# A change to a kernel

A Trainium2 kernel in raw Bass. Each change is traced through the code before it is run; then its result is given, and at the end why.

## The inputs

From the reference program:

~~~python
kernel_name = 'mk_early_fusion_d1_tok_img512_r4_073b1d'
~~~

The reference program's inputs, by name, type and shape:

~~~text
x: float32 [16, 3, 176, 208]
txt: float32 [16, 128, 128]
L0_tok_W: float32 [128, 768]
L0_tok_b: float32 [128]
L0_tok_cls_token: float32 [1, 1, 128]
L0_tok_pos_emb: float32 [1, 144, 1]
L0_attn_in_w: float32 [512, 128]
L0_attn_in_b: float32 [512]
L0_attn_conv_w: float32 [256, 1, 4]
L0_attn_conv_b: float32 [256]
L0_attn_xp_w: float32 [288, 256]
L0_attn_xp_b: float32 [288]
L0_attn_dt_w: float32 [256, 256]
L0_attn_dt_b: float32 [256]
L0_attn_A_log: float32 [256, 16]
L0_attn_D_skip: float32 [256]
L0_attn_out_w: float32 [128, 256]
L0_attn_out_b: float32 [128]
L0_attn_ln_g: float32 [128]
L0_attn_ln_b: float32 [128]
L0_ffn_Wr: float32 [128, 8]
L0_ffn_W1: float32 [8, 128, 512]
L0_ffn_b1: float32 [8, 512]
L0_ffn_W2: float32 [8, 512, 128]
L0_ffn_b2: float32 [8, 128]
~~~

## The kernel

This version passes the check below. Parts that the changes do not touch are left out, as marked.

~~~python
from contextlib import ExitStack
import concourse.bass as bass
from concourse import mybir
ALU = mybir.AluOpType
ACT = mybir.ActivationFunctionType
AX = mybir.AxisListType
F32 = mybir.dt.float32
BF16 = mybir.dt.bfloat16
I32 = mybir.dt.int32
P = 128
B = 16
NPATCH = 143
TI = NPATCH + 1
T = TI + 128
KT = 6
NH = 2
NS = 16
KC = 4
E = 8
FT = 4
CAP = 1024
CHUNK = 512
LOG_FLOOR = -13.815510557964274
LOG_EPS_HALF = 9.210340371976184
SERIES_BELOW = 1.0 / 128
NBITS = 30
S_GONE = -104.0
RANGES = [(0, 16, 16), (16, 48, 8), (64, T - 64, 2)]
V_INB, V_CB, V_DTIN, V_DTB, V_D, V_OUTB, V_LNG, V_LNB, V_EPS, V_LE, V_B1 = 0, 4, 6, 8, 10, 12, 13, 14, 15, 16, 17
V_B2 = V_B1 + E * FT
NV = V_B2 + E
def each_batch(eng, body):
    body(0, 0, True)
    body(1, 1, True)
# ... lines 35 to 50 left out
def nothing(*_):
    pass
def build_program(nc, patches, txt, tokw, tok_rows, tok_cols, vecs, inw, convw, xpw, xpb, dtw, alog, outw, wr,
                  w1, w2, ident_c, sel_c, group_c, below_c, mean_c, bits_i, bits_f, out):
    h_save = nc.dram_tensor("h_save", [P, B, T], F32, kind="Internal").ap()
    with ExitStack() as ctx:
        def sb(name, shape, dt=F32):
            return ctx.enter_context(nc.sbuf_tensor(name, shape, dt))
        def sem(name):
            return ctx.enter_context(nc.semaphore(name))
        bank = [ctx.enter_context(nc.psum_tensor(f"bank{i}", [P, 512], F32)) for i in range(8)]
        WORK = 10952
        work = sb("work", [P, WORK])
        xn = sb("xn", [P, B, T])
# ... lines 65 to 67 left out
        bc = sb("bc", [96, B, T], BF16)
        vec = sb("vec", [P, NV])
        hvec = sb("hvec", [P, NV])
        ident = sb("ident", [P, P])
        sel = sb("sel", [96, 32, P], BF16)
# ... lines 73 to 82 left out
        def view(arr, off, *shape, rows=P, dtype=F32):
            size = 1
            for d in shape:
                size *= d
            v = arr[0:rows, off:off + (size if dtype != BF16 else size // 2)]
            if dtype != F32:
                v = v.bitcast(dtype)
            names = "abcd"[:len(shape)]
            return v if len(shape) == 1 else v.rearrange(
                f"p ({' '.join(names)}) -> p {' '.join(names)}", **dict(zip(names, shape)))
# ... lines 93 to 97 left out
            def take(self, *shape, **kw):
                size = 1
                for d in shape:
                    size *= d
                v = view(work, self.off, *shape, **kw)
                self.off += size if kw.get("dtype") != BF16 else size // 2
                assert self.off <= WORK, self.off
                return v
# ... lines 106 to 111 left out
        stage_done = [sem(f"stage{k}_done") for k in range(9)]
        def fence(eng, k):
            eng.drain().then_inc(stage_done[k], 1)
            eng.wait_ge(stage_done[k], 4)
        passed = sem("passed")
        def apart(eng):
            eng.sem_inc(passed, 1)
# ... lines 119 to 127 left out
        EARLY = [(vec[:, :], vecs), (tokw_s, tokw), (tokr_s, tok_rows), (tokc_s, tok_cols), (meanm[:, :], mean_c)]
        LATE = [(ident[:, :], ident_c), (inw_s[:, :], inw), (convw_s[:, :], convw), (xpw_s[:, :, :], xpw),
# ... lines 130 to 226 left out
        SETUP = NH * (KC + 1) + 2
# ... lines 228 to 380 left out
        TILE = max(NH * g * (1 + tl) for _, tl, g in RANGES)
# ... lines 382 to 389 left out
        S = {n: sem(f"scan_{n}") for n in ("bmm", "cmm", "ccopy", "clip", "logsum", "logtail", "decay", "gate", "src",
                                           "inp", "state", "tail", "out", "added")}
        OF = {"pe": ("bmm", "cmm"), "act": ("ccopy", "decay", "gate"), "pool": ("out", "added"),
# ... lines 393 to 396 left out
        LAST = len(RANGES) - 1
# ... lines 398 to 415 left out
            def body(self, buf):
                return self.seg(buf)[:, :, 1:]
# ... lines 418 to 478 left out
            def head(x):
                until(act, "clip", x.k)
                until(act, "state", x.k - 2)
                nc.scalar.activation(x.body(s_a[x.s]), x.body(s_u), ACT.Exp).then_inc(S["decay"], 1)
                until(act, "logtail" if x.carries else "logsum", x.k)
                nc.scalar.activation(x.flat(s_L[x.s]), x.flat(s_L[x.s]), ACT.Tanh, scale=0.5,
                                     bias=vec[:, V_LE:V_LE + 1]).then_inc(S["gate"], 1)
                until(act, "cmm", x.k)
                until(act, "out", x.k - 2)
                nc.scalar.copy(s_c[x.s][:, 0:x.gb * x.tl], bank[2 + x.s][:, 0:x.gb * x.tl]).then_inc(S["ccopy"], 1)
# ... lines 489 to 516 left out
            def head(x):
                until(dve, "decay", x.k - 1)
                until(dve, "logsum", x.k - 1)
                if x.carried:
                    nc.vector.tensor_scalar(x.seg(s_u)[:, :, 0:1], x.carry(carryL).rearrange(
                        "p (s o) -> p s o", o=1), 1.0, None, ALU.mult).then_inc(s_pads, 1)
                for h in range(NH):
                    a = nc.vector.tensor_scalar(x.body_bh(s_u)[:, :, h, :], x.array(dt)[:, :, h, :],
                                                negA[:, h, bass.ds(x.n, 1)], LOG_FLOOR, ALU.mult, ALU.max)
                a.then_inc(S["clip"], 1)
                until(dve, "clip", x.k)
                until(dve, "inp", x.k - 2)
                nc.vector.tensor_tensor_scan(x.flat(s_L[x.s]), x.flat(s_mask), x.flat(s_u), 0.0, ALU.mult,
                                             ALU.add).then_inc(S["logsum"], 1)
                if x.carries:
                    until(dve, "logsum", x.k)
                    nc.vector.tensor_scalar(x.carry(carryL), x.seg(s_L[x.s])[:, :, x.tl:].rearrange(
                        "p s o -> p (s o)"), 1.0, None, ALU.mult).then_inc(S["logtail"], 1)
# ... lines 535 to 567 left out
                nc.gpsimd.tensor_tensor(x.array(xs), x.array(xs), x.body_bh(s_w[x.s]), ALU.add).then_inc(S["added"], 1)
# ... lines 569 to 629 left out
        bigx = xs[:, :, :, :].rearrange("p b h t -> p (b h t)")
        bigd = dt[:, :, :, :].rearrange("p b h t -> p (b h t)")
        bigy = dtx[:, :, :, :].rearrange("p b h t -> p (b h t)")
        lg_mm, lg_ev, lg_moved, rt_in, rt_pe, rt_dve, rt_act, rt_cand, wt_moved, w_in = (
            sem(n) for n in ("lg_mm", "lg_ev", "lg_moved", "rt_in", "rt_pe", "rt_dve", "rt_act", "rt_cand", "wt_moved",
                             "w_in"))
        lg = view(bigy, 0, B, T, rows=E)
        wrow = view(bigy, 0, B * T, rows=32)
        wq = view(bigy, B * T, B * T, rows=32, dtype=BF16)
        wsp = bc[:, :, :].rearrange("p b t -> p (b t)")
        lgr = view(bigx, 0, T)
        prob, flag, pick, ones_t = (view(bigx, T * i, T) for i in (1, 2, 3, 4))
        group, below = view(bigx, T * 5, P), view(bigx, T * 5 + P, P)
        bitI, bitF = view(bigx, T * 5 + 2 * P, NBITS, dtype=I32), view(bigx, T * 5 + 2 * P + 32, NBITS)
        sm = view(bigx, T * 5 + 2 * P + 64, 32)
        smi = sm.bitcast(I32)
        rowv = view(bigx, T * 5 + 2 * P + 96, P, rows=1)
        rowe = view(bigx, T * 5 + 3 * P + 96, E, rows=1)
        rowx = view(bigx, T * 5 + 3 * P + 96 + E, P, rows=1)
        C_MAX, C_NEG, C_SUM, C_INV, C_THR, C_CNT, C_ADD, C_CAND, C_GT, C_EQ, C_PRI, C_NEED = range(12)
        def col(c):
            return sm[:, c:c + 1]
        def coli(c):
            return smi[:, c:c + 1]
# ... lines 654 to 664 left out
        def route_sync(sp):
            sp.wait_ge(lg_ev, B)
            for e in range(E):
                sp.dma_start(lgr[e * B:(e + 1) * B, :], lg[e:e + 1, :, :]).then_inc(lg_moved, 16)
            sp.wait_ge(rt_dve, R_WEIGHTS)
            for e in range(E):
                sp.dma_start(wrow[NS + e:NS + e + 1, :].rearrange("e (b t) -> e b t", b=B),
                             pick[e * B:(e + 1) * B, :]).then_inc(wt_moved, 16)
        R_BITS = 8
        R_WEIGHTS = R_BITS + 3 * NBITS + 11
        def route_pe(pe):
            n = [0]
            def mm(out_, lhsT, rhs, ve, ac=0):
                pe.wait_ge(rt_dve, ve)
                if ac:
                    pe.wait_ge(rt_act, ac)
                n[0] += 1
                nc.tensor.matmul(out_, lhsT, rhs, start=True, stop=True).then_inc(rt_pe, 1)
            pe.wait_ge(rt_in, 16 * 4)
            pe.wait_ge(rt_dve, 2)
            nc.tensor.transpose(bank[4][0:1, 0:P], col(C_MAX), ident[:, :]).then_inc(rt_pe, 1)
            mm(bank[5][:, 0:1], rowx[:, :], ident[0:1, 0:1], 4)
            mm(bank[6][:, 0:1], group, col(C_SUM), 5, 1)
            with pe.Fori(0, NBITS) as i:
                pe.wait_ge(rt_dve, i * 3 + (R_BITS + 1))
                nc.tensor.matmul(bank[7][:, 0:1], group, col(C_CNT), start=True, stop=True).then_inc(rt_pe, 1)
            base = R_BITS + 3 * NBITS
            mm(bank[4][:, 0:1], group, col(C_GT), base + 2)
            mm(bank[5][:, 0:1], below, col(C_EQ), base + 4)
        def route_act(act):
            act.wait_ge(rt_dve, 5)
            nc.scalar.activation(prob, lgr, ACT.Exp, bias=col(C_NEG), accum_out=col(C_SUM)).then_inc(rt_act, 1)
        def route_dve(dve):
            n = [0]
            def did(ins):
                n[0] += 1
                ins.then_inc(rt_dve, 1)
                dve.wait_ge(rt_dve, n[0])
            dve.wait_ge(rt_in, 16 * 4)
            did(nc.vector.memset(ones_t, 1.0))
            dve.wait_ge(lg_moved, 16 * E)
            did(nc.vector.tensor_reduce(col(C_MAX), lgr, AX.X, ALU.max))
            dve.wait_ge(rt_pe, 1)
            did(nc.vector.tensor_reduce(rowe, bank[4][0:1, 0:P].rearrange("p (e b) -> p e b", e=E), AX.X,
                                        ALU.max))
            did(nc.vector.tensor_copy(rowx.rearrange("p (e b) -> p e b", e=E),
                                      rowe.rearrange("p (e o) -> p e o", o=1).to_broadcast([1, E, B])))
            dve.wait_ge(rt_pe, 2)
            did(nc.vector.tensor_scalar(col(C_NEG), bank[5][:, 0:1], -1.0, None, ALU.mult))
            dve.wait_ge(rt_pe, 3)
            did(nc.vector.reciprocal(col(C_INV), bank[6][:, 0:1]))
            did(nc.vector.tensor_scalar(prob, prob, col(C_INV), None, ALU.mult))
            did(nc.vector.memset(coli(C_THR), 0))
            assert n[0] == R_BITS
            with dve.Fori(0, NBITS) as i:
                nc.vector.tensor_tensor(coli(C_CAND), coli(C_THR), bitI[:, bass.ds(i, 1)],
                                        ALU.bitwise_or).then_inc(rt_cand, 1)
                dve.wait_ge(rt_cand, i + 1)
                nc.vector.tensor_scalar(flag, prob, col(C_CAND), None, ALU.is_ge, ALU.add,
                                        accum_out=col(C_CNT)).then_inc(rt_dve, 1)
                dve.wait_ge(rt_pe, i + 4)
                nc.vector.tensor_scalar(coli(C_ADD), bank[7][:, 0:1], float(CAP), bitF[:, bass.ds(i, 1)], ALU.is_ge,
                                        ALU.mult).then_inc(rt_dve, 1)
                dve.wait_ge(rt_dve, i * 3 + (R_BITS + 2))
                nc.vector.tensor_tensor(coli(C_THR), coli(C_THR), coli(C_ADD), ALU.bitwise_or).then_inc(rt_dve, 1)
                dve.wait_ge(rt_dve, i * 3 + (R_BITS + 3))
            n[0] += 3 * NBITS
            did(nc.vector.tensor_scalar(flag, prob, col(C_THR), None, ALU.is_gt))
            did(nc.vector.tensor_reduce(col(C_GT), flag, AX.X, ALU.add))
            did(nc.vector.tensor_scalar(lgr, prob, col(C_THR), None, ALU.is_equal))
            did(nc.vector.tensor_reduce(col(C_EQ), lgr, AX.X, ALU.add))
            did(nc.vector.tensor_tensor_scan(pick, ones_t, lgr, 0.0, ALU.mult, ALU.add))
            dve.wait_ge(rt_pe, 3 + NBITS + 2)
            did(nc.vector.tensor_scalar(pick, pick, bank[5][:, 0:1], bank[4][:, 0:1], ALU.add, ALU.add))
            did(nc.vector.tensor_scalar(pick, pick, float(CAP), None, ALU.is_le))
            did(nc.vector.tensor_tensor(pick, pick, lgr, ALU.mult))
            did(nc.vector.tensor_tensor(pick, pick, flag, ALU.add))
            did(nc.vector.tensor_tensor(pick, pick, prob, ALU.mult))
            did(nc.vector.memset(wrow, 0.0))
            assert n[0] == R_WEIGHTS
            dve.wait_ge(wt_moved, 16 * E)
            did(nc.vector.tensor_copy(wsp[0:32, :], wrow))
            did(nc.vector.tensor_tensor(wrow, wrow, wsp[0:32, :], ALU.subtract))
            did(nc.vector.tensor_copy(wq, wrow))
            did(nc.vector.tensor_copy(wsp[32:64, :], wq))
            did(nc.vector.tensor_tensor(wsp[64:96, :], wrow, wq, ALU.subtract))
        hid = [view(bigx, 2600 + i * FT * CHUNK, FT, CHUNK) for i in range(2)]
        w1_s = view(bigd, 0, E, FT * P)
        w2_s = view(bigd, E * FT * P, E, FT * P)
        part = [view(bigx, 2600 + 2 * FT * CHUNK + s * CHUNK, CHUNK) for s in range(2)]
        M = {n: sem(f"moe_{n}") for n in ("hid", "gelu", "out", "wmm", "oev", "scaled", "added")}
        stored = sem("stored")
        hflat = work[:, 0:B * T]
        xflat = xn[:, :, :].rearrange("p b t -> p (b t)")
        def experts(eng, before, head, tail, after):
            def chunk(c, n):
                before(c, n)
                head(c, n, 0, 0)
                for e in range(E):
                    if e + 1 < E:
                        head(c, n, e + 1, (e + 1) % 2)
                    tail(c, n, e, e % 2)
                after(c, n)
            with eng.Fori(0, B * T // CHUNK) as c:
                chunk(c, CHUNK)
            chunk(B * T // CHUNK, B * T % CHUNK)
        def tokens(arr, c, n):
            return arr[:, bass.ds(c * CHUNK, n)]
        def moe_pe(pe):
            pe.wait_ge(w_in, 32)
            def hidden(c, n, e, s):
                k = c * E + e
                for f in range(FT):
                    pe.wait_ge(M["gelu"], k * FT + (f + 1))
                    nc.tensor.matmul(bank[f][:, 0:n], w1_s[:, bass.ds(e, 1), f * P:(f + 1) * P].rearrange(
                        "p o m -> p (o m)"), tokens(xflat, c, n), start=True, stop=True).then_inc(M["hid"], 1)
            def outputs(c, n, e, s):
                k = c * E + e
                pe.wait_ge(M["scaled"], k + 1)
                nc.tensor.matmul(bank[6 + s][:, 0:n], sel[:, bass.ds(e + NS, 1), :].rearrange("p o m -> p (o m)"),
                                 tokens(wsp, c, n), start=True, stop=True).then_inc(M["wmm"], 1)
                pe.wait_ge(M["oev"], k + 1)
                for f in range(FT):
                    pe.wait_ge(M["gelu"], k * FT + (f + 1 + FT))
                    mm = nc.tensor.matmul(bank[4 + s][:, 0:n], w2_s[:, bass.ds(e, 1), f * P:(f + 1) * P].rearrange(
                        "p o m -> p (o m)"), hid[s][:, f, 0:n], start=(f == 0), stop=(f == FT - 1))
                mm.then_inc(M["out"], 1)
            pe.sem_inc(M["out"], 2)
            experts(pe, nothing, hidden, outputs, nothing)
        def moe_act(act):
            act.sem_inc(M["gelu"], FT)
            act.sem_inc(M["oev"], 2)
            def gelu(c, n, e, s):
                k = c * E + e
                act.wait_ge(M["out"], k + 1)
                for f in range(FT):
                    act.wait_ge(M["hid"], k * FT + (f + 1))
                    nc.scalar.activation(hid[s][:, f, 0:n], bank[f][:, 0:n], ACT.Gelu,
                                         bias=vec[:, bass.ds(e * FT + (V_B1 + f), 1)]).then_inc(M["gelu"], 1)
            def evict(c, n, e, s):
                k = c * E + e
                act.wait_ge(M["out"], k + 3)
                act.wait_ge(M["added"], k + 1)
                nc.scalar.activation(part[s][:, 0:n], bank[4 + s][:, 0:n], ACT.Identity,
                                     bias=vec[:, bass.ds(e + V_B2, 1)]).then_inc(M["oev"], 1)
            experts(act, nothing, gelu, evict, nothing)
        def moe_dve(dve):
            dve.sem_inc(M["scaled"], 2)
            dve.sem_inc(M["added"], 2)
            def add(c, n, e, s):
                k = c * E + e
                dve.wait_ge(M["oev"], k + 3)
                dve.wait_ge(M["wmm"], k + 1)
                nc.vector.tensor_tensor(part[s][:, 0:n], part[s][:, 0:n], bank[6 + s][:, 0:n],
                                        ALU.mult).then_inc(M["scaled"], 1)
                dve.wait_ge(M["scaled"], k + 3)
                dve.wait_ge(M["added"], k + 2)
                nc.vector.tensor_tensor(tokens(hflat, c, n), tokens(hflat, c, n), part[s][:, 0:n],
                                        ALU.add).then_inc(M["added"], 1)
            experts(dve, nothing, nothing, add, nothing)
        def moe_sync(sp):
            def store(c, n):
                sp.wait_ge(M["added"], c * E + (E + 2))
                sp.dma_start(out[:, bass.ds(c * CHUNK, n)], tokens(hflat, c, n)).then_inc(stored, 16)
            with sp.Fori(0, B * T // CHUNK) as c:
                store(c, CHUNK)
            store(B * T // CHUNK, B * T % CHUNK)
            sp.wait_ge(stored, 16 * (B * T // CHUNK + 1))
        @block.sync
        def _(sp):
            tok_sync(sp)
            sp.wait_ge(stage_done[1], 4)
            sp.dma_start(h_save, hT).then_inc(h_saved, 16)
            sp.wait_ge(stage_done[4], 4)
            sp.dma_start(hT, h_save).then_inc(h_back, 16)
            sp.wait_ge(stage_done[7], 4)
            for dst, src in ((group, group_c), (below, below_c), (bitI, bits_i), (bitF, bits_f)):
                sp.dma_start(dst, src).then_inc(rt_in, 16)
            sp.dma_start(w1_s, w1).then_inc(w_in, 16)
            sp.dma_start(w2_s, w2).then_inc(w_in, 16)
            route_sync(sp)
            moe_sync(sp)
        @block.tensor
        def _(pe):
            for k, stage in enumerate((tok_pe, ln_in.pe, conv_pe, steps_pe, scan_pe, gate_pe, ln_blk.pe, ln_moe.pe)):
                stage(pe)
                fence(pe, k)
            logits_pe(pe)
            route_pe(pe)
            fence(pe, 8)
            moe_pe(pe)
        @block.scalar
        def _(act):
            for k, stage in enumerate((tok_act, ln_in.act, conv_act, steps_act, scan_act, gate_act, ln_blk.act,
                                       ln_moe.act)):
                stage(act)
                fence(act, k)
            logits_act(act)
            route_act(act)
            fence(act, 8)
            moe_act(act)
        @block.vector
        def _(dve):
            for k, stage in enumerate((nothing, ln_in.dve, lambda e: (conv_setup_dve(e), conv_dve(e)), steps_dve,
                                       scan_dve, gate_dve, block_dve, ln_moe.dve)):
                stage(dve)
                fence(dve, k)
            route_dve(dve)
            fence(dve, 8)
            moe_dve(dve)
        @block.gpsimd
        def _(pool):
            for k, stage in enumerate((tok_pool, nothing, nothing, steps_pool, lambda e: (e.wait_ge(h_saved, 16), scan_pool(e)),
                                       nothing, nothing, nothing, nothing)):
                stage(pool)
                fence(pool, k)
def kernel(x, txt, L0_tok_W, L0_tok_b, L0_tok_cls_token, L0_tok_pos_emb, L0_attn_in_w, L0_attn_in_b, L0_attn_conv_w,
# ... lines 882 to 889 left out
    def cols(v):
        return np.asarray(v).reshape(-1, P).T
# ... lines 892 to 894 left out
    def const(v):
        return np.full((P, 1), v, f32)
# ... lines 897 to 903 left out
    sel = np.zeros((3, 32, 32, P), f32)
# ... lines 905 to 909 left out
    arrays = {
# ... lines 911 to 915 left out
        "vecs": np.concatenate([
            cols(L0_attn_in_b), cols(L0_attn_conv_b), cols(xpb[2 * NS:]), cols(L0_attn_dt_b), cols(L0_attn_D_skip),
            cols(L0_attn_out_b), cols(L0_attn_ln_g), cols(L0_attn_ln_b), const(1e-5), const(LOG_EPS_HALF),
            cols(L0_ffn_b1), cols(L0_ffn_b2)], axis=1),
# ... lines 920 to 929 left out
        "ident_c": np.eye(P, dtype=f32),
# ... lines 931 to 934 left out
        "bits_i": np.tile(bits, (P, 1)),
        "bits_f": np.tile(bits.astype(f32), (P, 1)),
    }
    nc = bacc.Bacc("TRN2", target_bir_lowering=False, num_devices=1)
    ins, aps = {}, {}
    for name, a in arrays.items():
        ins[name + "_in"] = np.ascontiguousarray(a)
        aps[name] = nc.dram_tensor(name + "_in", a.shape, mybir.dt.from_np(a.dtype), kind="ExternalInput").ap()
    out = nc.dram_tensor("out", (P, B * T), F32, kind="ExternalOutput").ap()
    build_program(nc, **aps, out=out)
    r = run_bass_kernel_spmd(nc, [ins], core_ids=[0])
    return r.results[0]["out"].reshape(P, B, T).transpose(1, 2, 0)
~~~

## The check

Each version is built for the chip and then run in the instruction-level simulator with its race detector on. The run must end, and the outputs must be finite and agree with the reference within bounds. A version can fail by a data race, a semaphore race, a deadlock, NaN or inf, wrong values, a read of memory that it has not written, or a refusal by the build. The simulator fills memory that was never written with NaN and refuses most reads of bytes that still belong to an earlier tile.

## Change 1, to the kernel above

~~~diff
--- before.py
+++ after.py
@@ -19,16 +19,20 @@
 E = 8
 FT = 4
 CAP = 1024
-CHUNK = 512
+UNIT = 512
+UNITS = E * CAP // UNIT
+TPU = UNIT // P
+NG = B * T // UNIT
+SETS = 6
 LOG_FLOOR = -13.815510557964274
 LOG_EPS_HALF = 9.210340371976184
 SERIES_BELOW = 1.0 / 128
+KB = -(-T // P)
 NBITS = 30
 S_GONE = -104.0
 RANGES = [(0, 16, 16), (16, 48, 8), (64, T - 64, 2)]
 V_INB, V_CB, V_DTIN, V_DTB, V_D, V_OUTB, V_LNG, V_LNB, V_EPS, V_LE, V_B1 = 0, 4, 6, 8, 10, 12, 13, 14, 15, 16, 17
-V_B2 = V_B1 + E * FT
-NV = V_B2 + E
+NV = V_B1 + E * FT
 def each_batch(eng, body):
     body(0, 0, True)
     body(1, 1, True)
@@ -51,8 +55,9 @@
 def nothing(*_):
     pass
 def build_program(nc, patches, txt, tokw, tok_rows, tok_cols, vecs, inw, convw, xpw, xpb, dtw, alog, outw, wr,
-                  w1, w2, ident_c, sel_c, group_c, below_c, mean_c, bits_i, bits_f, out):
+                  w1, w2, b2, ident_c, sel_c, group_c, below_c, mean_c, bits_i, bits_f, iota_c, place_c, out):
     h_save = nc.dram_tensor("h_save", [P, B, T], F32, kind="Internal").ap()
+    x_rows = nc.dram_tensor("x_rows", [B * T, P], F32, kind="Internal").ap()
     with ExitStack() as ctx:
         def sb(name, shape, dt=F32):
             return ctx.enter_context(nc.sbuf_tensor(name, shape, dt))
@@ -630,23 +635,41 @@
         bigx = xs[:, :, :, :].rearrange("p b h t -> p (b h t)")
         bigd = dt[:, :, :, :].rearrange("p b h t -> p (b h t)")
         bigy = dtx[:, :, :, :].rearrange("p b h t -> p (b h t)")
-        lg_mm, lg_ev, lg_moved, rt_in, rt_pe, rt_dve, rt_act, rt_cand, wt_moved, w_in = (
-            sem(n) for n in ("lg_mm", "lg_ev", "lg_moved", "rt_in", "rt_pe", "rt_dve", "rt_act", "rt_cand", "wt_moved",
-                             "w_in"))
+        lg_mm, lg_ev, lg_moved, rt_in, rt_pe, rt_dve, rt_act, rt_cand, place_in, b2_in, w_in = (
+            sem(n) for n in ("lg_mm", "lg_ev", "lg_moved", "rt_in", "rt_pe", "rt_dve", "rt_act", "rt_cand",
+                             "place_in", "b2_in", "w_in"))
         lg = view(bigy, 0, B, T, rows=E)
-        wrow = view(bigy, 0, B * T, rows=32)
-        wq = view(bigy, B * T, B * T, rows=32, dtype=BF16)
-        wsp = bc[:, :, :].rearrange("p b t -> p (b t)")
         lgr = view(bigx, 0, T)
         prob, flag, pick, ones_t = (view(bigx, T * i, T) for i in (1, 2, 3, 4))
-        group, below = view(bigx, T * 5, P), view(bigx, T * 5 + P, P)
-        bitI, bitF = view(bigx, T * 5 + 2 * P, NBITS, dtype=I32), view(bigx, T * 5 + 2 * P + 32, NBITS)
-        sm = view(bigx, T * 5 + 2 * P + 64, 32)
+        slotI = view(bigx, T * 5, T, dtype=I32)
+        group, below = view(bigx, T * 6, P), view(bigx, T * 6 + P, P)
+        bitI, bitF = view(bigx, T * 6 + 2 * P, NBITS, dtype=I32), view(bigx, T * 6 + 2 * P + 32, NBITS)
+        sm = view(bigx, T * 6 + 2 * P + 64, 32)
         smi = sm.bitcast(I32)
-        rowv = view(bigx, T * 5 + 2 * P + 96, P, rows=1)
-        rowe = view(bigx, T * 5 + 3 * P + 96, E, rows=1)
-        rowx = view(bigx, T * 5 + 3 * P + 96 + E, P, rows=1)
-        C_MAX, C_NEG, C_SUM, C_INV, C_THR, C_CNT, C_ADD, C_CAND, C_GT, C_EQ, C_PRI, C_NEED = range(12)
+        rowe = view(bigx, T * 6 + 2 * P + 96, E, rows=1)
+        rowx = view(bigx, T * 6 + 2 * P + 96 + E, P, rows=1)
+        C_MAX, C_NEG, C_SUM, C_INV, C_THR, C_CNT, C_ADD, C_CAND, C_GT, C_EQ = range(10)
+        m = Scratch()
+        tin = {"x": m.take(UNIT), "h": m.take(UNIT)}
+        trow = {"x": m.take(TPU, P), "h": m.take(TPU, P)}
+        gath = [m.take(TPU, P), *trow.values()]
+        xe = m.two(UNIT)
+        place = m.take(E, KB * B, SETS, dtype=BF16)
+        tokT = {n: m.take(KB, P) for n in ("lo", "hi", "w")}
+        lowx = m.take(P, dtype=BF16)
+        hot_hi = m.take(KB * B, E, dtype=BF16)
+        found = m.take(P, rows=SETS * E)
+        chosen = m.take(2, CAP // P)
+        idx = m.take(E, CAP // P, dtype=I32)
+        hot_lo = [view(bigy, i * KB * B * P // 2, KB * B, P, dtype=BF16) for i in range(2)]
+        told = [view(bigy, KB * B * P + i * KB * B * SETS * 4, KB * B, SETS, 8, dtype=BF16) for i in range(2)]
+        hid = [view(bigx, 2600 + i * FT * UNIT, FT, UNIT) for i in range(2)]
+        oute = [view(bigx, 2600 + (2 * FT + i) * UNIT, TPU, P) for i in range(2)]
+        weight = view(bigx, 2600 + (2 * FT + 2) * UNIT, E, CAP // P)
+        b2_s = view(xn[:, :, :].rearrange("p b t -> p (b t)"), 0, E, P)
+        w1_s = view(bigd, 0, E, FT * P)
+        w2_s = view(bigd, E * FT * P, E, FT * P)
+        assert CAP // P == 8 and B * T % UNIT == 256
         def col(c):
             return sm[:, c:c + 1]
         def coli(c):
@@ -666,12 +689,48 @@
             sp.wait_ge(lg_ev, B)
             for e in range(E):
                 sp.dma_start(lgr[e * B:(e + 1) * B, :], lg[e:e + 1, :, :]).then_inc(lg_moved, 16)
-            sp.wait_ge(rt_dve, R_WEIGHTS)
-            for e in range(E):
-                sp.dma_start(wrow[NS + e:NS + e + 1, :].rearrange("e (b t) -> e b t", b=B),
-                             pick[e * B:(e + 1) * B, :]).then_inc(wt_moved, 16)
+        NGA = NG + 1
+        EARLY_G = 1
+        t_cp, t_mm, t_ev, t_st = ({n: sem(f"rows_{w}_{n}") for n in "xh"} for w in ("cp", "mm", "ev", "st"))
+        source = {"x": xn[:, :, :].rearrange("p b t -> p (b t)"), "h": work[:, 0:B * T]}
+        target = {"x": x_rows, "h": out}
+        def group_cp(pool, i, n=UNIT):
+            for a in "xh":
+                if not (isinstance(i, int) and i == 0):
+                    pool.wait_ge(t_mm[a], i)
+                    apart(pool)
+                nc.gpsimd.tensor_copy(tin[a][:, 0:n], source[a][:, bass.ds(i * UNIT, n)]).then_inc(t_cp[a], 1)
+        def group_mm(pe, a, i, n=UNIT):
+            pe.wait_ge(t_cp[a], i + 1)
+            if not (isinstance(i, int) and i == 0):
+                pe.wait_ge(t_ev[a], i)
+            bk = bank[2 if a == "x" else 3]
+            for j in range(n // P):
+                t = nc.tensor.transpose(bk[:, j * P:(j + 1) * P], tin[a][:, j * P:(j + 1) * P], ident[:, :])
+            t.then_inc(t_mm[a], 1)
+        def group_ev(act, i, n=UNIT):
+            for a in "xh":
+                act.wait_ge(t_mm[a], i + 1)
+                if not (isinstance(i, int) and i == 0):
+                    act.wait_ge(t_st[a], 16 * i)
+                bk = bank[2 if a == "x" else 3]
+                nc.scalar.copy(trow[a][:, 0:n // P, :], bk[:, 0:n].rearrange("p (j c) -> p j c", c=P)).then_inc(
+                    t_ev[a], 1)
+        def group_store(sp, i, n=UNIT):
+            for a in "xh":
+                sp.wait_ge(t_ev[a], i + 1)
+                sp.dma_start(target[a][bass.ds(i * UNIT, n), :].rearrange("(j p) c -> p j c", p=P),
+                             trow[a][:, 0:n // P, :]).then_inc(t_st[a], 16)
+        def rows_pool(pool):
+            with pool.Fori(0, NG) as i:
+                group_cp(pool, i)
+            group_cp(pool, NG, B * T - NG * UNIT)
+        def rows_sync(sp):
+            with sp.Fori(0, NG) as i:
+                group_store(sp, i)
+            group_store(sp, NG, B * T - NG * UNIT)
         R_BITS = 8
-        R_WEIGHTS = R_BITS + 3 * NBITS + 11
+        R_END = R_BITS + 3 * NBITS
         def route_pe(pe):
             n = [0]
             def mm(out_, lhsT, rhs, ve, ac=0):
@@ -680,27 +739,54 @@
                     pe.wait_ge(rt_act, ac)
                 n[0] += 1
                 nc.tensor.matmul(out_, lhsT, rhs, start=True, stop=True).then_inc(rt_pe, 1)
-            pe.wait_ge(rt_in, 16 * 4)
+            for i in range(EARLY_G):
+                for a in "xh":
+                    group_mm(pe, a, i)
+            pe.wait_ge(rt_in, 16 * 5)
             pe.wait_ge(rt_dve, 2)
             nc.tensor.transpose(bank[4][0:1, 0:P], col(C_MAX), ident[:, :]).then_inc(rt_pe, 1)
             mm(bank[5][:, 0:1], rowx[:, :], ident[0:1, 0:1], 4)
             mm(bank[6][:, 0:1], group, col(C_SUM), 5, 1)
-            with pe.Fori(0, NBITS) as i:
+            def bit(i):
                 pe.wait_ge(rt_dve, i * 3 + (R_BITS + 1))
                 nc.tensor.matmul(bank[7][:, 0:1], group, col(C_CNT), start=True, stop=True).then_inc(rt_pe, 1)
-            base = R_BITS + 3 * NBITS
-            mm(bank[4][:, 0:1], group, col(C_GT), base + 2)
-            mm(bank[5][:, 0:1], below, col(C_EQ), base + 4)
+            pairs = NG - EARLY_G
+            with pe.Fori(0, pairs) as i:
+                bit(i * 2)
+                group_mm(pe, "x", i + EARLY_G)
+                bit(i * 2 + 1)
+                group_mm(pe, "h", i + EARLY_G)
+            bit(pairs * 2)
+            group_mm(pe, "x", NG, B * T - NG * UNIT)
+            bit(pairs * 2 + 1)
+            group_mm(pe, "h", NG, B * T - NG * UNIT)
+            with pe.Fori(pairs * 2 + 2, NBITS) as i:
+                bit(i)
+            mm(bank[4][:, 0:1], group, col(C_GT), R_END + 2)
+            mm(bank[5][:, 0:1], below, col(C_EQ), R_END + 4)
+            mm(bank[6][:, 0:1], below, col(C_CNT), R_END + 10)
+            for j, (src, ve) in enumerate(((prob, R_END + 10), (pick, R_END + 15), (flag, R_END + 17))):
+                pe.wait_ge(rt_dve, ve)
+                for k in range(KB):
+                    w = min(P, T - k * P)
+                    t = nc.tensor.transpose(bank[j][0:w, k * P:(k + 1) * P], src[:, k * P:k * P + w], ident[:, :])
+                t.then_inc(rt_pe, 1)
+        RT_SLOTS = 3 + NBITS + 3
         def route_act(act):
+            for i in range(EARLY_G):
+                group_ev(act, i)
             act.wait_ge(rt_dve, 5)
             nc.scalar.activation(prob, lgr, ACT.Exp, bias=col(C_NEG), accum_out=col(C_SUM)).then_inc(rt_act, 1)
+            with act.Fori(EARLY_G, NG) as i:
+                group_ev(act, i)
+            group_ev(act, NG, B * T - NG * UNIT)
         def route_dve(dve):
             n = [0]
             def did(ins):
                 n[0] += 1
                 ins.then_inc(rt_dve, 1)
                 dve.wait_ge(rt_dve, n[0])
-            dve.wait_ge(rt_in, 16 * 4)
+            dve.wait_ge(rt_in, 16 * 5)
             did(nc.vector.memset(ones_t, 1.0))
             dve.wait_ge(lg_moved, 16 * E)
             did(nc.vector.tensor_reduce(col(C_MAX), lgr, AX.X, ALU.max))
@@ -739,97 +825,211 @@
             did(nc.vector.tensor_scalar(pick, pick, float(CAP), None, ALU.is_le))
             did(nc.vector.tensor_tensor(pick, pick, lgr, ALU.mult))
             did(nc.vector.tensor_tensor(pick, pick, flag, ALU.add))
-            did(nc.vector.tensor_tensor(pick, pick, prob, ALU.mult))
-            did(nc.vector.memset(wrow, 0.0))
-            assert n[0] == R_WEIGHTS
-            dve.wait_ge(wt_moved, 16 * E)
-            did(nc.vector.tensor_copy(wsp[0:32, :], wrow))
-            did(nc.vector.tensor_tensor(wrow, wrow, wsp[0:32, :], ALU.subtract))
-            did(nc.vector.tensor_copy(wq, wrow))
-            did(nc.vector.tensor_copy(wsp[32:64, :], wq))
-            did(nc.vector.tensor_tensor(wsp[64:96, :], wrow, wq, ALU.subtract))
-        hid = [view(bigx, 2600 + i * FT * CHUNK, FT, CHUNK) for i in range(2)]
-        w1_s = view(bigd, 0, E, FT * P)
-        w2_s = view(bigd, E * FT * P, E, FT * P)
-        part = [view(bigx, 2600 + 2 * FT * CHUNK + s * CHUNK, CHUNK) for s in range(2)]
-        M = {n: sem(f"moe_{n}") for n in ("hid", "gelu", "out", "wmm", "oev", "scaled", "added")}
-        stored = sem("stored")
-        hflat = work[:, 0:B * T]
-        xflat = xn[:, :, :].rearrange("p b t -> p (b t)")
-        def experts(eng, before, head, tail, after):
-            def chunk(c, n):
-                before(c, n)
-                head(c, n, 0, 0)
-                for e in range(E):
-                    if e + 1 < E:
-                        head(c, n, e + 1, (e + 1) % 2)
-                    tail(c, n, e, e % 2)
-                after(c, n)
-            with eng.Fori(0, B * T // CHUNK) as c:
-                chunk(c, CHUNK)
-            chunk(B * T // CHUNK, B * T % CHUNK)
-        def tokens(arr, c, n):
-            return arr[:, bass.ds(c * CHUNK, n)]
+            did(nc.vector.tensor_reduce(col(C_CNT), pick, AX.X, ALU.add))
+            did(nc.vector.tensor_tensor_scan(flag, ones_t, pick, 0.0, ALU.mult, ALU.add))
+            did(nc.vector.scalar_tensor_tensor(flag, pick, -2.0 * CAP, flag, ALU.mult, ALU.add))
+            dve.wait_ge(rt_pe, RT_SLOTS)
+            did(nc.vector.tensor_scalar(slotI, flag, bank[6][:, 0:1], 2.0 * CAP - 1, ALU.add, ALU.add))
+            did(nc.vector.tensor_scalar(lgr.bitcast(I32), slotI, P - 1, None, ALU.bitwise_and))
+            did(nc.vector.tensor_copy(pick, lgr.bitcast(I32)))
+            did(nc.vector.tensor_scalar(slotI, slotI, 7, None, ALU.logical_shift_right))
+            did(nc.vector.tensor_copy(flag, slotI))
+            assert n[0] == R_END + 17
+            for a in tokT.values():
+                did(nc.vector.memset(a[:, KB - 1, :], 0.0))
+            w = T - (KB - 1) * P
+            for j, a in enumerate((tokT["w"], tokT["lo"], tokT["hi"])):
+                dve.wait_ge(rt_pe, RT_SLOTS + 1 + j)
+                did(nc.vector.tensor_copy(a[:, 0:KB - 1, :], bank[j][:, 0:(KB - 1) * P].rearrange(
+                    "p (k c) -> p k c", c=P)))
+                did(nc.vector.tensor_copy(a[0:w, KB - 1, :], bank[j][0:w, (KB - 1) * P:KB * P]))
+            dve.wait_ge(place_in, 16)
+            wT = tokT["w"]
+            for i in range(3):
+                for k in range(KB):
+                    ins = nc.vector.tensor_copy(
+                        place[:, :, k * B:(k + 1) * B, 3 + i:4 + i].rearrange("p e b o -> p e (b o)"),
+                        wT[:, k, :].rearrange("p (e b) -> p e b", e=E))
+                did(ins)
+                if i < 2:
+                    for k in range(KB):
+                        part = place[:, :, k * B:(k + 1) * B, 3 + i:4 + i].rearrange("p e b o -> p e (b o)")
+                        ins = nc.vector.tensor_tensor(wT[:, k, :].rearrange("p (e b) -> p e b", e=E),
+                                                      wT[:, k, :].rearrange("p (e b) -> p e b", e=E), part,
+                                                      ALU.subtract)
+                    did(ins)
+        C = {n: sem(f"slot_{n}") for n in ("hi", "lo", "told", "mm", "cp", "tr", "sum", "idx")}
+        M = {n: sem(f"moe_{n}") for n in ("tr", "xe", "hid", "gelu", "out", "bias", "scaled")}
+        gathered, scattered = sem("gathered"), sem("scattered")
+        def hot_dve(dve, e):
+            s = e % 2
+            if e >= 2:
+                dve.wait_ge(C["mm"], e - 1)
+            if e:
+                dve.wait_ge(C["told"], e)
+            def per_tile(a, w):
+                return a[:, :, e * B:(e + 1) * B].rearrange("p k (b o) -> p k b o", o=1).to_broadcast([P, KB, B, w])
+            def over_tiles(w):
+                return lowx[:, 0:w].rearrange("p (k b w) -> p k b w", k=1, b=1).to_broadcast([P, KB, B, w])
+            nc.vector.tensor_tensor(hot_hi.rearrange("p (k b) w -> p k b w", k=KB), per_tile(tokT["hi"], 8),
+                                    over_tiles(8), ALU.is_equal).then_inc(C["hi"], 1)
+            nc.vector.tensor_tensor(hot_lo[s].rearrange("p (k b) w -> p k b w", k=KB), per_tile(tokT["lo"], P),
+                                    over_tiles(P), ALU.is_equal).then_inc(C["lo"], 1)
+            dve.wait_ge(C["hi"], e + 1)
+            nc.vector.tensor_tensor(
+                told[s],
+                hot_hi.rearrange("p t (o w) -> p t o w", o=1).to_broadcast([P, KB * B, SETS, 8]),
+                place[:, e, :, :].rearrange("p t (s o) -> p t s o", o=1).to_broadcast([P, KB * B, SETS, 8]),
+                ALU.mult).then_inc(C["told"], 1)
+        def slots_pe(pe, e):
+            s = e % 2
+            pe.wait_ge(C["lo"], e + 1)
+            pe.wait_ge(C["told"], e + 1)
+            if e:
+                pe.wait_ge(C["sum"], e)
+            for t in range(KB * B):
+                w = P if t < (KB - 1) * B else T - (KB - 1) * P
+                mm = nc.tensor.matmul(bank[7][0:SETS * 8, 0:P],
+                                      told[s][0:w, t, :, :].rearrange("p s w -> p (s w)"), hot_lo[s][0:w, t, :],
+                                      start=(t == 0), stop=(t == KB * B - 1))
+            mm.then_inc(C["mm"], 1)
+        def slots_tr(pe, e):
+            pe.wait_ge(C["cp"], e + 1)
+            nc.tensor.transpose(bank[7][:, P:P + SETS * 8], found, ident[0:SETS * 8, 0:SETS * 8]).then_inc(C["tr"], 1)
+        def slots_act(act, e):
+            act.wait_ge(C["mm"], e + 1)
+            if e:
+                act.wait_ge(C["tr"], e)
+            nc.scalar.copy(found, bank[7][0:SETS * 8, 0:P]).then_inc(C["cp"], 1)
+        def slots_dve(dve, e):
+            dve.wait_ge(C["tr"], e + 1)
+            parts = bank[7][:, P:P + SETS * 8].rearrange("p (v s w) -> p v w s", v=2, s=3)
+            nc.vector.tensor_reduce(chosen, parts, AX.X, ALU.add).then_inc(C["sum"], 1)
+            dve.wait_ge(C["sum"], e + 1)
+            nc.vector.tensor_copy(idx[:, e, :], chosen[:, 0, :]).then_inc(C["idx"], 1)
+            nc.vector.tensor_copy(weight[:, e, :], chosen[:, 1, :]).then_inc(C["idx"], 1)
+            dve.wait_ge(C["idx"], 2 * e + 2)
+        def tile_of(u, j):
+            return u // 2, u % 2 * TPU + j
+        def moe_pool(pool):
+            def gather(u):
+                if u % 2 == 0:
+                    pool.wait_ge(C["idx"], u + 2)
+                if u >= 3:
+                    pool.wait_ge(M["tr"], u - 2)
+                for j in range(TPU):
+                    e, g = tile_of(u, j)
+                    pool.indirect_dma_start(gath[u % 3][:, j, :], None, x_rows, bass.IndirectOffsetOnAxis(
+                        ap=idx[:, e, g:g + 1], axis=0)).then_inc(gathered, 16)
+            def scatter(u):
+                pool.wait_ge(M["scaled"], u + 1)
+                if u % 2 == 0 and u:
+                    pool.wait_ge(scattered, 16 * TPU * u)
+                for j in range(TPU):
+                    e, g = tile_of(u, j)
+                    pool.indirect_dma_start(out, bass.IndirectOffsetOnAxis(ap=idx[:, e, g:g + 1], axis=0),
+                                            oute[u % 2][:, j, :], None, compute_op=ALU.add).then_inc(scattered, 16)
+            pool.wait_ge(t_st["x"], 16 * NGA)
+            pool.wait_ge(t_st["h"], 16 * NGA)
+            gather(0)
+            gather(1)
+            for u in range(UNITS):
+                if u + 2 < UNITS:
+                    gather(u + 2)
+                scatter(u)
+            pool.wait_ge(scattered, 16 * TPU * UNITS)
         def moe_pe(pe):
+            def rows_to_channels(u):
+                pe.wait_ge(gathered, 16 * TPU * (u + 1))
+                if u:
+                    pe.wait_ge(M["xe"], u)
+                for j in range(TPU):
+                    t = nc.tensor.transpose(bank[4][:, j * P:(j + 1) * P], gath[u % 3][:, j, :], ident[:, :])
+                t.then_inc(M["tr"], 1)
+            def hidden(u):
+                pe.wait_ge(M["xe"], u + 1)
+                for f in range(FT):
+                    if u:
+                        pe.wait_ge(M["gelu"], FT * (u - 1) + f + 1)
+                    nc.tensor.matmul(bank[f][:, 0:UNIT], w1_s[:, u // 2, f * P:(f + 1) * P], xe[u % 2], start=True,
+                                     stop=True).then_inc(M["hid"], 1)
+            def outputs(u):
+                if u >= 2:
+                    pe.wait_ge(M["bias"], u - 1)
+                for j in range(TPU):
+                    for f in range(FT):
+                        if j == 0:
+                            pe.wait_ge(M["gelu"], FT * u + f + 1)
+                        mm = nc.tensor.matmul(bank[5 + u % 2][:, j * P:(j + 1) * P],
+                                              hid[u % 2][:, f, j * P:(j + 1) * P],
+                                              w2_s[:, u // 2, f * P:(f + 1) * P], start=(f == 0), stop=(f == FT - 1))
+                mm.then_inc(M["out"], 1)
+            slots_pe(pe, 0)
+            slots_tr(pe, 0)
             pe.wait_ge(w_in, 32)
-            def hidden(c, n, e, s):
-                k = c * E + e
+            rows_to_channels(0)
+            for u in range(UNITS):
+                e = (u + 3) // 2
+                finds = (u % 2 == 1 or u == 0) and e < E
+                hidden(u)
+                if u + 1 < UNITS:
+                    rows_to_channels(u + 1)
+                if finds:
+                    slots_pe(pe, e)
+                    if u == 0:
+                        slots_tr(pe, e)
+                outputs(u)
+                if finds and u:
+                    slots_tr(pe, e)
+        def moe_act(act):
+            def channels(u):
+                act.wait_ge(M["tr"], u + 1)
+                if u >= 2:
+                    act.wait_ge(M["hid"], FT * (u - 1))
+                nc.scalar.copy(xe[u % 2], bank[4][:, 0:UNIT]).then_inc(M["xe"], 1)
+            def gelu(u):
+                if u >= 2:
+                    act.wait_ge(M["out"], u - 1)
                 for f in range(FT):
-                    pe.wait_ge(M["gelu"], k * FT + (f + 1))
-                    nc.tensor.matmul(bank[f][:, 0:n], w1_s[:, bass.ds(e, 1), f * P:(f + 1) * P].rearrange(
-                        "p o m -> p (o m)"), tokens(xflat, c, n), start=True, stop=True).then_inc(M["hid"], 1)
-            def outputs(c, n, e, s):
-                k = c * E + e
-                pe.wait_ge(M["scaled"], k + 1)
-                nc.tensor.matmul(bank[6 + s][:, 0:n], sel[:, bass.ds(e + NS, 1), :].rearrange("p o m -> p (o m)"),
-                                 tokens(wsp, c, n), start=True, stop=True).then_inc(M["wmm"], 1)
-                pe.wait_ge(M["oev"], k + 1)
-                for f in range(FT):
-                    pe.wait_ge(M["gelu"], k * FT + (f + 1 + FT))
-                    mm = nc.tensor.matmul(bank[4 + s][:, 0:n], w2_s[:, bass.ds(e, 1), f * P:(f + 1) * P].rearrange(
-                        "p o m -> p (o m)"), hid[s][:, f, 0:n], start=(f == 0), stop=(f == FT - 1))
-                mm.then_inc(M["out"], 1)
-            pe.sem_inc(M["out"], 2)
-            experts(pe, nothing, hidden, outputs, nothing)
-        def moe_act(act):
-            act.sem_inc(M["gelu"], FT)
-            act.sem_inc(M["oev"], 2)
-            def gelu(c, n, e, s):
-                k = c * E + e
-                act.wait_ge(M["out"], k + 1)
-                for f in range(FT):
-                    act.wait_ge(M["hid"], k * FT + (f + 1))
-                    nc.scalar.activation(hid[s][:, f, 0:n], bank[f][:, 0:n], ACT.Gelu,
-                                         bias=vec[:, bass.ds(e * FT + (V_B1 + f), 1)]).then_inc(M["gelu"], 1)
-            def evict(c, n, e, s):
-                k = c * E + e
-                act.wait_ge(M["out"], k + 3)
-                act.wait_ge(M["added"], k + 1)
-                nc.scalar.activation(part[s][:, 0:n], bank[4 + s][:, 0:n], ACT.Identity,
-                                     bias=vec[:, bass.ds(e + V_B2, 1)]).then_inc(M["oev"], 1)
-            experts(act, nothing, gelu, evict, nothing)
+                    act.wait_ge(M["hid"], FT * u + f + 1)
+                    nc.scalar.activation(hid[u % 2][:, f, :], bank[f][:, 0:UNIT], ACT.Gelu,
+                                         bias=vec[:, V_B1 + u // 2 * FT + f:V_B1 + u // 2 * FT + f + 1]).then_inc(
+                                             M["gelu"], 1)
+            slots_act(act, 0)
+            channels(0)
+            for u in range(UNITS):
+                e = (u + 3) // 2
+                gelu(u)
+                if u + 1 < UNITS:
+                    channels(u + 1)
+                if (u % 2 == 1 or u == 0) and e < E:
+                    slots_act(act, e)
         def moe_dve(dve):
-            dve.sem_inc(M["scaled"], 2)
-            dve.sem_inc(M["added"], 2)
-            def add(c, n, e, s):
-                k = c * E + e
-                dve.wait_ge(M["oev"], k + 3)
-                dve.wait_ge(M["wmm"], k + 1)
-                nc.vector.tensor_tensor(part[s][:, 0:n], part[s][:, 0:n], bank[6 + s][:, 0:n],
-                                        ALU.mult).then_inc(M["scaled"], 1)
-                dve.wait_ge(M["scaled"], k + 3)
-                dve.wait_ge(M["added"], k + 2)
-                nc.vector.tensor_tensor(tokens(hflat, c, n), tokens(hflat, c, n), part[s][:, 0:n],
-                                        ALU.add).then_inc(M["added"], 1)
-            experts(dve, nothing, nothing, add, nothing)
-        def moe_sync(sp):
-            def store(c, n):
-                sp.wait_ge(M["added"], c * E + (E + 2))
-                sp.dma_start(out[:, bass.ds(c * CHUNK, n)], tokens(hflat, c, n)).then_inc(stored, 16)
-            with sp.Fori(0, B * T // CHUNK) as c:
-                store(c, CHUNK)
-            store(B * T // CHUNK, B * T % CHUNK)
-            sp.wait_ge(stored, 16 * (B * T // CHUNK + 1))
+            def weigh(u):
+                dve.wait_ge(M["out"], u + 1)
+                if u >= 2:
+                    dve.wait_ge(scattered, 16 * TPU * (u - 1))
+                nc.vector.tensor_tensor(
+                    oute[u % 2], bank[5 + u % 2][:, 0:UNIT].rearrange("p (j c) -> p j c", c=P),
+                    b2_s[:, u // 2:u // 2 + 1, :].to_broadcast([P, TPU, P]), ALU.add).then_inc(M["bias"], 1)
+                dve.wait_ge(M["bias"], u + 1)
+                for j in range(TPU):
+                    e, g = tile_of(u, j)
+                    ins = nc.vector.tensor_scalar(oute[u % 2][:, j, :], oute[u % 2][:, j, :],
+                                                  weight[:, e, g:g + 1], None, ALU.mult)
+                ins.then_inc(M["scaled"], 1)
+            hot_dve(dve, 0)
+            slots_dve(dve, 0)
+            hot_dve(dve, 1)
+            slots_dve(dve, 1)
+            hot_dve(dve, 2)
+            dve.wait_ge(b2_in, 16)
+            for u in range(UNITS):
+                if u % 2 == 0 and u and u // 2 + 2 < E:
+                    hot_dve(dve, u // 2 + 2)
+                weigh(u)
+                if u % 2 == 1 and (u + 3) // 2 < E:
+                    slots_dve(dve, (u + 3) // 2)
         @block.sync
         def _(sp):
             tok_sync(sp)
@@ -837,13 +1037,18 @@
             sp.dma_start(h_save, hT).then_inc(h_saved, 16)
             sp.wait_ge(stage_done[4], 4)
             sp.dma_start(hT, h_save).then_inc(h_back, 16)
-            sp.wait_ge(stage_done[7], 4)
+            sp.wait_ge(stage_done[6], 4)
             for dst, src in ((group, group_c), (below, below_c), (bitI, bits_i), (bitF, bits_f)):
                 sp.dma_start(dst, src).then_inc(rt_in, 16)
             sp.dma_start(w1_s, w1).then_inc(w_in, 16)
             sp.dma_start(w2_s, w2).then_inc(w_in, 16)
+            sp.wait_ge(stage_done[7], 4)
+            sp.dma_start(lowx, iota_c).then_inc(rt_in, 16)
+            sp.dma_start(place.rearrange("p e t s -> p (e t s)"), place_c).then_inc(place_in, 16)
             route_sync(sp)
-            moe_sync(sp)
+            rows_sync(sp)
+            sp.wait_ge(t_cp["x"], NGA)
+            sp.dma_start(b2_s.rearrange("p e c -> p (e c)"), b2).then_inc(b2_in, 16)
         @block.tensor
         def _(pe):
             for k, stage in enumerate((tok_pe, ln_in.pe, conv_pe, steps_pe, scan_pe, gate_pe, ln_blk.pe, ln_moe.pe)):
@@ -851,7 +1056,6 @@
                 fence(pe, k)
             logits_pe(pe)
             route_pe(pe)
-            fence(pe, 8)
             moe_pe(pe)
         @block.scalar
         def _(act):
@@ -861,7 +1065,6 @@
                 fence(act, k)
             logits_act(act)
             route_act(act)
-            fence(act, 8)
             moe_act(act)
         @block.vector
         def _(dve):
@@ -870,14 +1073,15 @@
                 stage(dve)
                 fence(dve, k)
             route_dve(dve)
-            fence(dve, 8)
             moe_dve(dve)
         @block.gpsimd
         def _(pool):
             for k, stage in enumerate((tok_pool, nothing, nothing, steps_pool, lambda e: (e.wait_ge(h_saved, 16), scan_pool(e)),
-                                       nothing, nothing, nothing, nothing)):
+                                       nothing, nothing, nothing)):
                 stage(pool)
                 fence(pool, k)
+            rows_pool(pool)
+            moe_pool(pool)
 def kernel(x, txt, L0_tok_W, L0_tok_b, L0_tok_cls_token, L0_tok_pos_emb, L0_attn_in_w, L0_attn_in_b, L0_attn_conv_w,
            L0_attn_conv_b, L0_attn_xp_w, L0_attn_xp_b, L0_attn_dt_w, L0_attn_dt_b, L0_attn_A_log, L0_attn_D_skip,
            L0_attn_out_w, L0_attn_out_b, L0_attn_ln_g, L0_attn_ln_b, L0_ffn_Wr, L0_ffn_W1, L0_ffn_b1, L0_ffn_W2,
@@ -907,6 +1111,10 @@
     q = np.arange(P)
     same = q[:, None] // B == q[None] // B
     bits = (1 << np.arange(NBITS - 1, -1, -1)).astype(np.int32)
+    place = np.zeros((P, E, KB, B, SETS), f32)
+    place[..., 0] = q[:, None, None, None]
+    place[..., 1] = T * np.arange(B)
+    place[..., 2] = P * np.arange(KB)[:, None]
     arrays = {
         "patches": patches.transpose(0, 2, 1, 3),
         "txt": np.asarray(txt).transpose(2, 0, 1),
@@ -916,7 +1124,7 @@
         "vecs": np.concatenate([
             cols(L0_attn_in_b), cols(L0_attn_conv_b), cols(xpb[2 * NS:]), cols(L0_attn_dt_b), cols(L0_attn_D_skip),
             cols(L0_attn_out_b), cols(L0_attn_ln_g), cols(L0_attn_ln_b), const(1e-5), const(LOG_EPS_HALF),
-            cols(L0_ffn_b1), cols(L0_ffn_b2)], axis=1),
+            cols(L0_ffn_b1)], axis=1),
         "inw": np.asarray(L0_attn_in_w).T,
         "convw": np.asarray(L0_attn_conv_w).reshape(NH, P, KC).transpose(1, 0, 2).reshape(P, NH * KC),
         "xpw": halves(np.asarray(L0_attn_xp_w).T),
@@ -927,11 +1135,14 @@
         "wr": np.asarray(L0_ffn_Wr),
         "w1": np.asarray(L0_ffn_W1).transpose(1, 0, 2),
         "w2": np.asarray(L0_ffn_W2).reshape(E, FT, P, P).transpose(2, 0, 1, 3).reshape(P, E, FT * P),
+        "b2": np.broadcast_to(np.asarray(L0_ffn_b2).reshape(1, E * P), (P, E * P)),
         "ident_c": np.eye(P, dtype=f32),
         "sel_c": sel.reshape(96, 32, P).astype(ml_dtypes.bfloat16),
         "group_c": same.astype(f32),
         "below_c": (same & (q[:, None] < q[None])).astype(f32),
         "mean_c": np.full((P, P), 1 / P, f32),
+        "iota_c": np.tile(np.arange(P), (P, 1)).astype(ml_dtypes.bfloat16),
+        "place_c": place.reshape(P, -1).astype(ml_dtypes.bfloat16),
         "bits_i": np.tile(bits, (P, 1)),
         "bits_f": np.tile(bits.astype(f32), (P, 1)),
     }
@@ -940,7 +1151,7 @@
     for name, a in arrays.items():
         ins[name + "_in"] = np.ascontiguousarray(a)
         aps[name] = nc.dram_tensor(name + "_in", a.shape, mybir.dt.from_np(a.dtype), kind="ExternalInput").ap()
-    out = nc.dram_tensor("out", (P, B * T), F32, kind="ExternalOutput").ap()
+    out = nc.dram_tensor("out", (B * T, P), F32, kind="ExternalOutput").ap()
     build_program(nc, **aps, out=out)
     r = run_bass_kernel_spmd(nc, [ins], core_ids=[0])
-    return r.results[0]["out"].reshape(P, B, T).transpose(1, 2, 0)
+    return r.results[0]["out"].reshape(B, T, P)
~~~

### Trace

1. The diff, in order.
- Constants: UNIT=512, UNITS=16, TPU=4, NG=8, SETS=6, KB=3; NV loses the b2 columns.
- New DRAM `x_rows`; inputs `b2`, `iota_c`, `place_c`.
- Views: `bigx` re-laid, new `work` scratch, `hot_lo`/`told` in `bigy`, `b2_s` over `xn`.
- New row export: Pool copies, PE transposes into banks 2 and 3, Act copies, SP stores; semaphores `t_cp`, `t_mm`, `t_ev`, `t_st`.
- `route_pe`: groups interleaved with the bits; new transposes into banks 0, 1, 2.
- `route_act` runs `group_ev`; `route_dve` computes slots, `tokT`, `place`.
- Dense experts become gather, compute and scatter-add; semaphores `C`, `M`, `gathered`, `scattered`.
- SP loads route constants and weights after stage 6; fence 8 is removed.
- Host: `place`, `b2`, new output shape.

2. Space. `bigx` holds 16·2·272=8704 words. Route views end at 1632+256+96+8+128=2120, below 2600; `hid` ends at 6696, `oute` at 7720, `weight` at 7784. `bigd` needs 8192. In `bigy`, `hot_lo` ends at 6144 and `told` at 8448. The scratch takes sum to 6352 words (1024+1024+512+1024+1152+1152+64+192+128+16+64). The start offset of `Scratch` is left out; if it is B·T=4352, the end is 10704, under 10952, and the `take` assert guards it.

3. DVE counts. R_END=8+90=98. The `did` calls then run: flag 1, C_GT 2, lgr 3, C_EQ 4, scan 5, three on `pick` 6 to 8, add 9, C_CNT 10, scan 11, scalar_tensor 12, slotI 13, and 14, copy 15, shift 16, copy 17. The PE waits +2, +4, +10, +10, +15, +17 all match. On the PE side `rt_pe` is 3, then 33, 35, 36; RT_SLOTS=36 matches.

4. Group trips. PE sends group 0 early. The loop of 7 trips issues bits 0 to 13 and groups 1 to 7; bits 14 and 15 go with group 8 (256 columns); the last loop covers bits 16 to 29. Pool at i=1 waits `t_mm` ≥ 1. Act at i=1 waits `t_st` ≥ 16, and SP stores i=1 only after `t_ev` ≥ 2, so one store per array is in flight. The end values are `t_mm`=`t_ev`=9 and `t_st`=144=16·NGA. No cycle appears: Act's early eviction precedes the Exp that PE waits for.

5. Do the moved SP loads overwrite live data? They follow `stage_done[6]`, while `ln_moe` still runs. The scratch of that norm is left out, so this is not judged. `b2_s` is written after `t_cp["x"]` ≥ 9 and after `lg_ev` ≥ 16, which close Pool's and the logits' reads of `xn`. Which banks the logits use is also left out, so the early writes to banks 2 and 3 are not judged against them.

6. Slot arithmetic. A picked token gets cum + below − 2048 + 2047 = cum − 1; an unpicked one gets at least 2047, hence hi ≥ 15, which matches none of 0..7. The token index is q + 272b + 128k; 272b = 16·17b with 17b ≤ 255 is exact in bf16. The weight is split into three bf16 parts. The values hold.

7. Who reads banks 0, 1 and 2 when the new transposes write them? The loop is `for j, (src, ve) in enumerate(...)` with `nc.tensor.transpose(bank[j][0:w, k * P:(k + 1) * P], ...)`. For j=2 it waits only `pe.wait_ge(rt_dve, ve)` with ve=98+17=115. Bank 2 last received group 8 of "x", which Act reads with `nc.scalar.copy(trow[a]..., bk[:, 0:n]...)`, columns 0 to 255, announced by `t_ev["x"]`=9.

8. Does anything carry that Act read to PE before j=2? `group_mm(pe, "x", 8)` waits `t_ev["x"]` ≥ 8, the previous group. `group_mm(pe, "h", 8)` waits `t_ev["h"]` ≥ 8, from Act's group 7, before the read in question. Bits 16 to 29 wait only on `rt_dve`. DVE in that span waits on `rt_cand`, `rt_pe` and itself; its only Act-dependent input is the Exp, through PE's `rt_act` ≥ 1, which precedes Act's groups 1 to 8. `place_in` and `rt_in` are SP loads issued before `rows_sync`. Hence no chain passes through `t_ev["x"]`=9.

9. Is the overlap real? Act reads bank 2, all 128 partitions, columns 0:256. PE writes bank 2, partitions 0:128, columns 0:128 and 128:256 for k=0,1. Same bytes, Act against PE. If store 7 is slow, Act is held at `t_st["x"]` ≥ 128 while PE and DVE finish the bits. The old bank-wide separation by fence 8 is gone, and it came after routing anyway. The Trainium skill's PSUM page requires semaphore guarding per bank and quadrant for different engines, so this is an unordered pair.

10. Banks 0 and 1 have no group reader. Bank 3 is next written by `hidden(0)` after `M["xe"]` ≥ 1, which Act posts after its last group, so it closes. Bank 4 reuse follows DVE through `C["told"]`.

11. Expert slots. `slots_pe(e)` waits `C["sum"]` ≥ e before reusing bank 7. `hot_dve(2)` waits `mm` ≥ 1. `gather(4)` needs `idx` ≥ 6 from expert 2, whose matmuls PE issues at u=1; no deadlock. `gath` reuse at u=3 waits `tr` ≥ 1. `trow` becomes a gather target only after `t_st` = 144.

12. Gather semaphore. `gather(0)` and `gather(1)` put eight DMAs in flight on `gathered`, while PE waits 64 for the first four. The skill's DMA page warns that two in-flight DMAs sharing a semaphore can satisfy an earlier count. `scattered` has the same form: DVE at u=2 waits 64 with units 0 and 1 both in flight. This is a second possible fault, met later than bank 2. Whether the simulator orders these on the Pool queue is not shown.

13. Ranking. The missing order between Act's copy of the last "x" group from bank 2 and PE's transposes of `flag` into bank 2 comes first, and no wait on any schedule covers it. The shared `gathered` count follows. The forecast is a data race on PSUM bank 2; the remaining doubt is that Act normally finishes well before the last bits.

Verdict before the run: it fails with a data race (chance of passing: 27 in 100).

### Result

The version failed with a data race.

~~~text
PsumBankConflict: PSUM bank conflict (core 0): PE WRITE(bank2) and the earlier Activation READ(bank2) both use PSUM bank 2, partitions 0-31, and nothing orders them: the earlier instruction is Activation instruction #617 and engine PE is only synchronized with Activation instructions through #616.
Prior Instruction I-2919 : ACT TensorCopy wait:S[rows_st_x]>=128 out=[dt.float32@work_set+5376:[[10952, 128], [1, 256]]] in=[dt.float32@bank2_set:[[512, 128], [1, 256]]]  update:S[rows_ev_x]++1
Current Instruction I-1092 :  PE Matmult wait:S[rt_dve]>=115 out=[dt.float32@bank2_set:[[512, 128], [1, 128]]] in=[dt.float32@ident_set:[[128, 128], [1, 128]], dt.float32@xs_set+544:[[8704, 128], [1, 128]]] start_tensor_calc=True stop_tensor_calc=True is_transpose=True tile_size=(128, 128) tile_position=(0, 0) 
~~~

## Trying a fix

Steps 7 and 8 found it: Activation #617 is the last "x" copy, waiting `rows_st_x` at 128; the Matmult waiting `rt_dve` at 115 is the j=2 transpose. PE lacks `rows_ev_x` at 9. Step 12's shared DMA counts leave order equally open, so they are split by buffer.

~~~diff
--- before.py
+++ after.py
@@ -768,4 +768,6 @@
             for j, (src, ve) in enumerate(((prob, R_END + 10), (pick, R_END + 15), (flag, R_END + 17))):
                 pe.wait_ge(rt_dve, ve)
+                if j == 2:
+                    pe.wait_ge(t_ev["x"], NGA)
                 for k in range(KB):
                     w = min(P, T - k * P)
@@ -861,5 +863,6 @@
         C = {n: sem(f"slot_{n}") for n in ("hi", "lo", "told", "mm", "cp", "tr", "sum", "idx")}
         M = {n: sem(f"moe_{n}") for n in ("tr", "xe", "hid", "gelu", "out", "bias", "scaled")}
-        gathered, scattered = sem("gathered"), sem("scattered")
+        gathered = [sem(f"gathered{i}") for i in range(3)]
+        scattered = [sem(f"scattered{i}") for i in range(2)]
         def hot_dve(dve, e):
             s = e % 2
@@ -921,13 +924,15 @@
                     e, g = tile_of(u, j)
                     pool.indirect_dma_start(gath[u % 3][:, j, :], None, x_rows, bass.IndirectOffsetOnAxis(
-                        ap=idx[:, e, g:g + 1], axis=0)).then_inc(gathered, 16)
+                        ap=idx[:, e, g:g + 1], axis=0)).then_inc(gathered[u % 3], 16)
             def scatter(u):
                 pool.wait_ge(M["scaled"], u + 1)
                 if u % 2 == 0 and u:
-                    pool.wait_ge(scattered, 16 * TPU * u)
+                    for done in scattered:
+                        pool.wait_ge(done, 16 * TPU * (u // 2))
                 for j in range(TPU):
                     e, g = tile_of(u, j)
                     pool.indirect_dma_start(out, bass.IndirectOffsetOnAxis(ap=idx[:, e, g:g + 1], axis=0),
-                                            oute[u % 2][:, j, :], None, compute_op=ALU.add).then_inc(scattered, 16)
+                                            oute[u % 2][:, j, :], None, compute_op=ALU.add).then_inc(
+                                                scattered[u % 2], 16)
             pool.wait_ge(t_st["x"], 16 * NGA)
             pool.wait_ge(t_st["h"], 16 * NGA)
@@ -938,8 +943,9 @@
                     gather(u + 2)
                 scatter(u)
-            pool.wait_ge(scattered, 16 * TPU * UNITS)
+            for done in scattered:
+                pool.wait_ge(done, 16 * TPU * (UNITS // 2))
         def moe_pe(pe):
             def rows_to_channels(u):
-                pe.wait_ge(gathered, 16 * TPU * (u + 1))
+                pe.wait_ge(gathered[u % 3], 16 * TPU * (u // 3 + 1))
                 if u:
                     pe.wait_ge(M["xe"], u)
@@ -1009,5 +1015,5 @@
                 dve.wait_ge(M["out"], u + 1)
                 if u >= 2:
-                    dve.wait_ge(scattered, 16 * TPU * (u - 1))
+                    dve.wait_ge(scattered[u % 2], 16 * TPU * (u // 2))
                 nc.vector.tensor_tensor(
                     oute[u % 2], bank[5 + u % 2][:, 0:UNIT].rearrange("p (j c) -> p j c", c=P),
~~~

`t_ev["x"]` reaches 9 without any later PE work, so the new wait orders bank 2 and cannot deadlock. Each gather semaphore is raised again only after `M["tr"]`, each scatter semaphore only after `M["scaled"]`, hence after the waits they could disturb; the scatter ends are 512 each. Three more semaphores are needed. Remaining doubt: the accumulating scatters of one expert overlap in time on `out`, and the expert stage has not yet been shown to run clean. Chance of passing: 70 in 100.

The patched version passed the check.

The run confirms that the bank 2 race is gone; the patched version was not run on a chip. The added wait cures the fault. It gives up only the freedom of the `flag` transposes to run ahead of Act's last "x" copy. By the code, the split of `gathered` and `scattered` removes a second fault: the increments of unit 1 are ordered neither after the wait that counts unit 0 nor after the increments of unit 0. No run reached the shared counts or tested that hunk alone, so it is not proven needed for the check.

## Why change 1 failed

The rule is the Trainium skill's PSUM page: accesses of one bank and quadrant by two engines need a semaphore between them. Before the change, routing wrote only banks 4 to 7, and fence 8 stood ahead of the experts' banks 0 to 3. Keeping fence 8 would not have ordered the `flag` transposes, which belong to routing and come before its place.

A chip can be harmed. If store 7 is slow, the transpose overwrites columns not yet copied, which corrupts exported rows. Simultaneous access raises `PSUM_COLLISION`, by the same page.

The trace in hindsight. The forecast was right. Steps 7 and 8 decided it. The result also confirms the wait of 128 from step 9, and the `Scratch` start that step 2 supposed: `work_set+5376` is 4352+1024. Step 13's remaining doubt, that Act normally finishes earlier, is settled: the checker asks for an order, not an overlap.

One clause of step 8 is false: the Exp is not DVE's only Act-dependent input in that span. The `rt_pe` counts also carry PE's waits on `t_ev`, and with them Act's evictions through group 7. Group 8 is still not among them, so the step's conclusion holds. Step 6's formula drops a term: with `below` added, a picked token's slot is cum + below − 1, which is what the code computes.

Step 5 left the `ln_moe` scratch and the logits banks open because those lines are left out; the patched version passed with both as they were. Step 12's second fault, the shared counts, was not reached by the failing run. The patched version does not have it: `gathered[u % 3]` and `scattered[u % 2]` give each buffer its own count.

To carry over. When a pipelined producer and evictor are interleaved with other work, check that the next writer of the PSUM bank is ordered after the final eviction, by its own wait or through a chain of waits. The loop's own waits reach only the one before it.
